# A change to a kernel

A Trainium2 kernel in raw Bass for eight cores. Each change is traced through the code before it is run; then its result is given, and at the end why.

## The inputs

From the reference program:

~~~python
kernel_name = 'mk_early_fusion_d1_tok_img256_r4_07d63d'
~~~

The reference program's inputs, by name, type and shape, before any split over the cores:

~~~text
x: float32 [8, 1, 1024, 64]
txt: float32 [8, 512, 64]
L0_tok_d_gamma_batched: float32 [1024, 1024]
L0_tok_Wq: float32 [64, 64]
L0_tok_bq: float32 [64]
L0_tok_Wk: float32 [64, 64]
L0_tok_bk: float32 [64]
L0_tok_Wv: float32 [64, 64]
L0_tok_bv: float32 [64]
L0_tok_Wo: float32 [64, 64]
L0_tok_bo: float32 [64]
L0_tok_prelu_a: float32 []
L0_attn_fw_norm: float32 [64]
L0_attn_fw_in_proj: float32 [256, 64]
L0_attn_fw_conv_w: float32 [128, 4]
L0_attn_fw_conv_b: float32 [128]
L0_attn_fw_x_proj: float32 [36, 128]
L0_attn_fw_dt_w: float32 [128, 4]
L0_attn_fw_dt_b: float32 [128]
L0_attn_fw_A_log: float32 [128, 16]
L0_attn_fw_D: float32 [128]
L0_attn_fw_out_proj: float32 [64, 128]
L0_attn_bw_norm: float32 [64]
L0_attn_bw_in_proj: float32 [256, 64]
L0_attn_bw_conv_w: float32 [128, 4]
L0_attn_bw_conv_b: float32 [128]
L0_attn_bw_x_proj: float32 [36, 128]
L0_attn_bw_dt_w: float32 [128, 4]
L0_attn_bw_dt_b: float32 [128]
L0_attn_bw_A_log: float32 [128, 16]
L0_attn_bw_D: float32 [128]
L0_attn_bw_out_proj: float32 [64, 128]
L0_ffn_attention_mask: float32 [8, 1, 1, 1024]
L0_ffn_wr: float32 [64, 1]
L0_ffn_br: float32 [1]
L0_ffn_w1: float32 [64, 256]
L0_ffn_b1: float32 [256]
L0_ffn_w2: float32 [256, 64]
L0_ffn_b2: float32 [64]
~~~

## The kernel

This version passes the check below. Parts that the changes do not touch are left out, as marked.

~~~python
from contextlib import ExitStack
import concourse.bass as bass
import concourse.mybir as mybir
from concourse.alu_op_type import AluOpType as ALU
F32 = mybir.dt.float32
BF16 = mybir.dt.bfloat16
ACT = mybir.ActivationFunctionType
AX_X = mybir.AxisListType.X
NCORES = 8
P = 128
DM = 64
TI, TX = 1024, 512
L = TI + TX
NT, NI = L // P, TI // P
DI = 128
NS = 16
RK = 4
CH = 512
NC = L // CH
TC = CH // P
HID = 4 * DM
KK = L // 2 - 1
EPS = 1e-5
TAPS = 4
UNITS = [(1, 2), (0, 0), (0, 1), (1, 1), (0, 2), (1, 0)]
NU = len(UNITS)
# ... lines 27 to 40 stand in the diff
def at_least(eng, sem, value):
    if value > 0:
        eng.wait_ge(sem, value)
def build(nc, T, out):
    with ExitStack() as ctx:
        def sb(name, shape, dt=F32):
            return ctx.enter_context(nc.sbuf_tensor(name, shape, dt))
        def sem(name):
            return ctx.enter_context(nc.semaphore(name))
        psum = ctx.enter_context(nc.psum_tensor("psum", [P, 8, 512], F32))
        bank = [psum[:, i, :] for i in range(8)]
        W = {}
        packs = {}
        for pname, pack in (("mix", PACK_MIX), ("ssm", PACK_SSM), ("ffn", PACK_FFN)):
            packs[pname] = sb(f"{pname}_weights", [P, width(pack)])
            o = 0
            for name, n in pack:
                W[name] = packs[pname][:, o:o + n]
                o += n
        ident = W["ident"]
# ... lines 61 to 68 stand in the diff
        q_ext = sb("q_ext", [P, TI])
        k_ext = sb("k_ext", [P, TI])
        v_all = sb("v_all", [P, NI, DM])
        mixed = sb("mixed", [P, 4, CH])
        r_t = sb("r_t", [P, 2, CH])
        y_bias = sb("y_bias", [P, TC, DM])
# ... lines 75 to 77 left out
        x_rms = sb("x_rms", [P, NC, TC, 2, DM])
        stat = sb("stat", [P, NC, 10, TC])
        S1, MEAN, VE, LOG, R0, NW, RSTD, VAR, RSTD2, R2 = range(10)
        x_pair = sb("x_pair", [P, L + 8])
        xc = sb("xc", [P, 2, L])
        sz = sb("sz", [P, 2, L])
# ... lines 84 to 107 stand in the diff
        stat3 = sb("stat3", [P, 10, NT])
        WT, Q = VAR, RSTD2
        row_sum = sb("row_sum", [P, 2, NT])
        threshold = sb("threshold", [P, NT])
        later = sb("later", [P, 1])
        ones_b = sb("ones_b", [P, P], BF16)
# ... lines 114 to 123 left out
        pick_done = sem("pick_filled")
        qk_mm, qk_copied = sem("qk_multiplied"), sem("qk_copied")
        v_mm = sem("v_multiplied")
        sc_mm, sc_mixed, ret_mm = sem("scores_multiplied"), sem("scores_mixed"), sem("retained_added")
# ... lines 128 to 131 left out
        xn_turned, xn_copied = sem("normed_turned"), sem("normed_copied")
        conv_mm, silu_done = sem("conv_multiplied"), sem("silu_done")
        raw_mm, rep_mm = sem("raw_delta_multiplied"), sem("bc_multiplied")
# ... lines 135 to 147 stand in the diff
        x_summed = sem("x_summed")
        turned3, xt_copied = sem("turned3"), sem("xl_turned_copied")
        row_mm, row_copied = sem("weight_row_multiplied"), sem("weight_row_copied")
# ... lines 151 to 157 left out
        def tiles(c):
            return slice(TC * c, TC * (c + 1))
        def cols(c):
            return slice(CH * c, CH * (c + 1))
# ... lines 162 to 183 stand in the diff
            other = c - 1 if d == 0 else c + 1
            return max(chunk_ready(x) for x in (c, other) if 0 <= x < NC)
        TURN_BANK = {0: 4, 1: 5, 2: 5}
# ... lines 187 to 193 stand in the diff
            sp.dma_start(packs["mix"][:, :], T["pack_mix"]).then_inc(mix_in, 16)
            for i in range(8):
                hh, s = i // 4, 2 * (i % 4)
# ... lines 197 to 213 stand in the diff
                    .then_inc(out_stored, 16)
            sp.wait_ge(out_stored, 32)
        @block.gpsimd
# ... lines 217 to 258 stand in the diff
            pool.wait_ge(x_summed, NC)
            pool.wait_ge(final, 5)
            g_.tensor_tensor(y_out[:, 0:TC, :], y_out[:, 0:TC, :], x_sum[:, 0:TC, :], ALU.add).then_inc(out_ready, 1)
        @block.scalar
        def _(act):
            a = nc.scalar
            act.dma_start(resid[:, NI:NT, :], T["txt"].rearrange("(t p) d -> p t d", p=P)).then_inc(txt_in, 16)
            act.dma_start(packs["ssm"][:, :], T["pack_ssm"]).then_inc(ssm_in, 16)
            act.dma_start(packs["ffn"][:, :], T["pack_ffn"]).then_inc(ffn_in, 16)
            nc.scalar.preload_act_table_set("natural_log_exp_and_others")
            for i in range(2):
                act.wait_ge(qk_mm, i + 1)
                a.activation(q_ext[:, cols(i)], bank[i][:, :], ACT.Copy)
                a.activation(k_ext[0:DM, cols(i)], bank[i][DM:P, :], ACT.Copy).then_inc(qk_copied, 1)
            act.wait_ge(v_mm, 1)
            a.activation(v_all[:, :, :], bank[2][:, :].rearrange("p (s d) -> p s d", s=NI), ACT.Copy).then_inc(qk_copied, 1)
            def retained(hh):
                act.wait_ge(ret_mm, NI * (hh + 1))
                a.activation(r_t[:, hh, :], bank[4 + hh][:, :], ACT.Copy).then_inc(ret_copied, 1)
            def roots(c):
                n = chunk_ready(c) - 1
                for k, (step, src) in enumerate(((6, VE), (13, R2))):
# ... lines 281 to 283 left out
                    a.activation(stat[:, c, R0, :], stat[:, c, LOG, :], ACT.Exp, scale=-0.5).then_inc(ln_exp, 1)
            def normed(c):
# ... lines 286 to 288 left out
                a.activation(x_pair[DM:P, 2 + CH * c:2 + CH * (c + 1)], bank[TURN_BANK[c]][DM:P, :], ACT.Copy).then_inc(xn_copied, 1)
            def silus(u):
                d, c = UNITS[u]
                act.wait_ge(conv_mm, 2 * u + 1)
                a.activation(xc[:, d, cols(c)], bank[CONV_BANK[u]][:, :], ACT.Silu, bias=W["conv_b"][:, d:d + 1]).then_inc(silu_done, 1)
                act.wait_ge(conv_mm, 2 * u + 2)
                a.activation(sz[:, d, cols(c)], bank[CONV_BANK[u] + 1][:, :], ACT.Silu).then_inc(silu_done, 1)
            def raw(u):
                d, _ = UNITS[u]
                act.wait_ge(raw_mm, u + 1)
# ... lines 299 to 337 stand in the diff
            retained(0)
            roots(0)
            retained(1)
# ... lines 341 to 345 left out
            for u in range(2, NU):
                silus(u)
            act.wait_ge(prep_v, 5)
# ... lines 349 to 356 stand in the diff
                a.activation(stat3[:, LOG, tiles(c)], stat3[:, VE, tiles(c)], ACT.Ln).then_inc(n3_log, 1)
                act.wait_ge(n3_log, m + 1)
                a.activation(stat3[:, R0, tiles(c)], stat3[:, LOG, tiles(c)], ACT.Exp, scale=-0.5).then_inc(n3_exp, 1)
            def turned(m):
                c = FINAL_ORDER[m]
                act.wait_ge(turned3, m + 1)
                for odd in range(2):
                    a.activation(xl_t[0:DM, cols(c)].rearrange("p (t o q) -> p t o q", o=2, q=P)[:, :, odd, :],
                                 SIDE[DM * odd:DM * (odd + 1), 0:2 * P].rearrange("p (t q) -> p t q", q=P),
                                 ACT.Copy).then_inc(xt_copied, 1)
            def weight_row(m):
# ... lines 368 to 387 stand in the diff
                    a.activation(hid[:, hg, cols(FINAL_ORDER[m])], bank[HID_BANKS[m] + hg][:, :], ACT.Gelu_apprx_tanh,
                                 bias=W["b_1"][:, hg:hg + 1]).then_inc(hid_done, 1)
            def ffn_out(m):
                c = FINAL_ORDER[m]
                act.wait_ge(ffn_mm, m + 1)
                for odd in range(2):
                    rows = slice(DM * odd, DM * (odd + 1))
# ... lines 395 to 414 left out
        def _(pe):
            t_ = nc.tensor
            def mm(o, lhsT, rhs, start=True, stop=True, **kw):
                return t_.matmul(o, lhsT, rhs, start=start, stop=stop, **kw)
# ... lines 419 to 421 left out
            for i in range(2):
                mm(bank[i][:, :], W["w_qk"], x_t[:, cols(i)]).then_inc(qk_mm, 1)
# ... lines 424 to 428 left out
            def score(j):
                hh, s = divmod(j, NI)
                at_least(pe, sc_mixed, j - 3)
                mm(bank[j % 4][:, :], k_ext[:, s * P:(s + 1) * P], q_ext[:, cols(hh)]).then_inc(sc_mm, 1)
            def retain(j):
                hh, s = divmod(j, NI)
                rows = slice(DM * (s % 2), DM * (s % 2) + DM)
                pe.wait_ge(sc_mixed, j + 1)
# ... lines 437 to 451 left out
            def conv(u):
# ... lines 453 to 456 left out
                at_least(pe, silu_done, 2 * max((w + 1 for w in range(u) if CONV_BANK[w] == CONV_BANK[u]), default=0))
                if 0 < CONV_BANK[u] + 1 < 4:
                    pe.wait_ge(sc_mixed, 2 * NI)
                mm(bank[CONV_BANK[u]][:, :], tap_w[:, d, 0, :], x_pair[:, o:o + CH], stop=False)
                mm(bank[CONV_BANK[u]][:, :], tap_w[:, d, 1, :], x_pair[:, o + 2:o + 2 + CH], start=False).then_inc(conv_mm, 1)
                mm(bank[CONV_BANK[u] + 1][:, :], gate_w[:, d, :], x_pair[:, at:at + CH]).then_inc(conv_mm, 1)
# ... lines 463 to 500 stand in the diff
                    if j % 2 == 0:
                        pe.wait_ge(gamma_in[j // 2], 16)
                    score(j)
# ... lines 504 to 518 left out
                if j == NI + 3:
                    mixer_out(0)
            mixer_out(1)
            turn(0)
            conv(1)
# ... lines 524 to 541 stand in the diff
                last.then_inc(turned3, 1)
            def router(m):
                pe.wait_ge(ffn_in, 16)
                pe.wait_ge(xt_copied, 2 * m + 2)
                mm(SIDE[:, :], W["w_r"], xl_t[:, cols(FINAL_ORDER[m])]).then_inc(row_mm, 1)
            def weight_columns(m):
                pe.wait_ge(row_copied, m + 1)
                for q in range(TC):
# ... lines 550 to 579 stand in the diff
                for hg in range(2):
                    mm(bank[HID_BANKS[m] + hg][:, :], W["w_1"][:, hg * P:(hg + 1) * P], xl_t[:, cols(FINAL_ORDER[m])])\
                        .then_inc(hid_mm, 1)
            def ffn_out(m):
                c = FINAL_ORDER[m]
                for hg in range(2):
                    pe.wait_ge(hid_done, 2 * m + hg + 1)
                    last = mm(bank[HID_BANKS[m]][:, :], W["w_2"][:, hg * P:(hg + 1) * P], hid[:, hg, cols(c)],
                              start=hg == 0, stop=hg == 1)
# ... lines 589 to 594 stand in the diff
            def ranks(k):
                j = COMPARE_ORDER[k]
                pe.wait_ge(compared, k + 1)
                for t in range(j, NT):
                    last = mm(bank[3][:, t:t + 1], higher[:, j, t * P:(t + 1) * P], ones_b[:, 0:1],
                              start=False, stop=k == NT - 1, skip_group_check=True)
# ... lines 601 to 622 left out
        def _(dve):
# ... lines 624 to 627 left out
            def mix(j):
# ... lines 629 to 632 left out
                v.tensor_tensor(mixed[:, j % 4, :], gamma[:, hh, s, :], bank[j % 4][:, :], ALU.mult).then_inc(sc_mixed, 1)
            def prelus(hh):
# ... lines 635 to 639 left out
                v.tensor_tensor(y_bias[:, :, :], y, bias, ALU.add).then_inc(prelu, 1)
                dve.wait_ge(prelu, n + 1)
                v.tensor_scalar(y_neg[:, :, :], y_bias[:, :, :], 0.0, W["slope"][:, 0:1], ALU.min, ALU.mult).then_inc(prelu, 1)
# ... lines 643 to 652 left out
            def norm(c):
# ... lines 654 to 676 left out
                for i, step in enumerate(steps):
# ... lines 678 to 680 left out
                    if i == 0 and c >= TI // CH:
                        dve.wait_ge(txt_in, 16)
                    if i == 6:
                        dve.wait_ge(ln_exp, 2 * n + 1)
                    if i == 14:
# ... lines 686 to 739 stand in the diff
                mix(j)
            dve.wait_ge(ssm_in, 16)
            for d in range(2):
                v.scalar_tensor_tensor(
                    tap_w[:, d, :, :],
                    W["in_x"][:, d * DI:(d + 1) * DI].rearrange("p (o c) -> p o c", o=1).to_broadcast([P, 2, DI]),
# ... lines 746 to 748 left out
                v.tensor_scalar(gate_w[:, d, :], W["in_z"][:, d * DI:(d + 1) * DI], W["norm"][:, d:d + 1], None,
                                ALU.mult).then_inc(prep_v, 1)
            dve.wait_ge(a_exp, 1)
            v.tensor_scalar(a_neg[:, :], a_neg[:, :], -1.0, None, ALU.mult).then_inc(prep_v, 1)
# ... lines 753 to 766 left out
            v.tensor_reduce(later[:, :], W["before"], AX_X, ALU.add).then_inc(thr, 1)
            dve.wait_ge(thr, 1)
            for j in range(NT):
                v.tensor_scalar(threshold[:, j:j + 1], later[:, :], -1.0, float(KK - (NT - 1 - j) * P),
                                ALU.mult, ALU.add).then_inc(thr, 1)
            v.memset(xl_t[DM:P, :], 1.0)
# ... lines 773 to 781 stand in the diff
                def st(k):
                    return stat3[:, k, tiles(c)]
                todo = [
                    lambda: v.tensor_reduce(st(S1), x, AX_X, ALU.add),
                    lambda: v.tensor_scalar(st(MEAN), st(S1), 1.0 / DM, None, ALU.mult),
                    lambda: v.tensor_tensor(y, x, over(st(MEAN), DM), ALU.subtract),
                    lambda: v.tensor_tensor(sq, y, y, ALU.mult),
                    lambda: v.tensor_reduce(st(VAR), sq, AX_X, ALU.add),
                    lambda: v.tensor_scalar(st(VE), st(VAR), 1.0 / DM, EPS, ALU.mult, ALU.add),
                    *newton(st, RSTD, VE),
                    lambda: v.tensor_tensor(y, y, over(st(RSTD), DM), ALU.mult),
                ]
                assert len(todo) == N3_OPS
                for i in steps:
                    at_least(dve, n3, N3_OPS * m + i)
                    if i == 0:
                        dve.wait_ge(added, max(k + 1 for k in range(NU) if UNITS[k][1] == c))
                    if i == 6:
                        dve.wait_ge(n3_exp, m + 1)
                    todo[i]().then_inc(n3, 1)
            def weight_column(m):
                dve.wait_ge(wcol_mm, m + 1)
                v.tensor_copy(stat3[:, WT, tiles(FINAL_ORDER[m])], SIDE[:, 0:TC]).then_inc(wcol_done, 1)
            def compare(j):
# ... lines 806 to 810 left out
                last = v.scalar_tensor_tensor(hi[:, lo:up], w_row[:, lo:up], w, W["before"], ALU.is_le, ALU.mult,
                                              accum_out=row_sum[:, 0, j:j + 1])
                if j < NT - 1:
                    last = v.tensor_scalar(hi[:, up:L], w_row[:, up:L], w, 0.0, ALU.is_le, ALU.add,
                                           accum_out=row_sum[:, 1, j:j + 1])
                last.then_inc(compared, 1)
            def last_gate():
                d, c = UNITS[NU - 1]
# ... lines 819 to 842 stand in the diff
            skip(NU - 1)
            last_gate()
# ... lines 845 to 858 left out
            dve.wait_ge(compared, NT)
            dve.wait_ge(thr, 1 + NT)
            q = st3(Q)
            v.tensor_tensor(q, row_sum[:, 0, :], threshold[:, :], ALU.add).then_inc(final, 1)
            dve.wait_ge(final, 1)
            v.tensor_tensor(q, q, row_sum[:, 1, :], ALU.add).then_inc(final, 1)
            dve.wait_ge(final, 2)
            dve.wait_ge(ranked, NT)
            v.tensor_tensor(q, bank[3][:, 0:NT], q, ALU.is_lt).then_inc(final, 1)
            dve.wait_ge(final, 3)
            v.tensor_tensor(q, q, st3(WT), ALU.mult).then_inc(final, 1)
            dve.wait_ge(final, 4)
            dve.wait_ge(y_turned, NC)
            for k, (lo, up) in enumerate(((0, 8), (8, NT))):
                v.tensor_tensor(y_out[:, lo:up, :], bank[4 + k][:, 0:(up - lo) * DM].rearrange("p (t d) -> p t d", d=DM),
                                over(q[:, lo:up], DM), ALU.mult).then_inc(final, 1)
            dve.wait_ge(final, 6)
            dve.wait_ge(x_summed, NC)
            v.tensor_tensor(y_out[:, TC:NT, :], y_out[:, TC:NT, :], x_sum[:, TC:NT, :], ALU.add).then_inc(final, 1)
def pack(layout, arrays):
    import numpy as np
    parts = []
# ... lines 881 to 883 left out
    return np.ascontiguousarray(np.concatenate(parts, axis=1))
def layouts(I):
# ... lines 886 to 890 left out
    def both(n):
        return [np.asarray(I[f"L0_attn_{d}_{n}"]) for d in ("fw", "bw")]
    def side(arrays):
        return np.concatenate(arrays, axis=1)
    def down(*arrays):
        return np.concatenate(arrays, axis=0)
# ... lines 897 to 903 stand in the diff
    A["w_o2"] = down(tok("Wo"), tok("Wo"))
    A["b_o"] = np.repeat(tok("bo")[None], P, axis=0)
    A["slope"] = np.repeat(tok("prelu_a").reshape(1, 1), P, axis=0)
    A["ident"] = eye
    A["in_x"] = side([down(w[0:DI].T, w[0:DI].T) for w in both("in_proj")])
    none = np.zeros((DM, DI), np.float32)
    A["in_z"] = side([down(none, w[DI:].T) if d == 0 else down(w[DI:].T, none) for d, w in enumerate(both("in_proj"))])
    taps = [w.T if d == 0 else w.T[::-1] for d, w in enumerate(both("conv_w"))]
# ... lines 912 to 925 stand in the diff
    A["b_2"] = col(np.concatenate([ffn("b2"), ffn("b2")]))
    A["w_r"] = np.repeat(down(ffn("wr"), ffn("br")[None]), P, axis=1)
    A["before"] = np.triu(np.ones((P, P), np.float32), 1)
    return {"pack_mix": pack(PACK_MIX, A), "pack_ssm": pack(PACK_SSM, A), "pack_ffn": pack(PACK_FFN, A)}
def kernel(**inputs):
# ... lines 931 to 938 left out
    T = {n: nc.dram_tensor(f"in_{n}", a.shape, F32, kind="ExternalInput").ap() for n, a in maps[0].items()}
# ... lines 940 to 944 left out
~~~

## The check

Each version is built for the chip and then run in the instruction-level simulator with its race detector on. The run must end, and the outputs must be finite and agree with the reference within bounds. A version can fail by a data race, a semaphore race, a deadlock, NaN or inf, wrong values, a read of memory that it has not written, or a refusal by the build. The simulator fills memory that was never written with NaN and refuses most reads of bytes that still belong to an earlier tile. The race detector takes semaphore waits and drains, with what follows from them, as order. Queue order serves between TensorE's matmuls and transposes, except in the row-tile case below; on another engine it does not order a compute instruction's write after an earlier compute instruction's read, whatever the distance. It also counts as data races, when nothing orders them, two engines on one PSUM bank and 32-partition quadrant, reads included; two matmuls from different row tiles of one tiling mode into one bank and quadrant; and two Pool instructions in which different Q7 cores both read or both write the same 16 partitions, the cores being counted from each operand's start partition. A wait on an engine's compute instruction covers its earlier compute instructions. Most reads of SBUF or PSUM bytes last written under another tensor's name are refused, padding included.

## Change 1, to the kernel above

~~~diff
--- before.py
+++ after.py
@@ -27,14 +27,11 @@
 NORM_ORDER = [2, 0, 1]
 FINAL_ORDER = [1, 2, 0]
 HID_BANKS, EARLY_RANKS = [0, 2, 0], 2
-GS = 4
-GC = 2
-NG = NS // GS
-SEG = CH + 1
+TPC, NSTRIP, PAIRS = 16, 4, 8
 PACK_MIX = [("w_qk", 2 * DM), ("w_v", DM), ("w_o2", DM), ("b_o", DM), ("slope", 1), ("ident", P)]
-PACK_SSM = [("in_x", 2 * DI), ("conv_w", 2 * 2 * DI), ("norm", 2), ("in_z", 2 * DI), ("bc_rep", 2 * 96),
-            ("xp_dt", 2 * DI), ("dt_w", 2 * DI), ("out_w", 2 * DM), ("a_log", 2 * NS), ("conv_b", 2),
-            ("dt_b", 2), ("skip_d", 2), ("fold", 32), ("part_mask", 2)]
+PACK_SSM = [("in_x", 2 * DI), ("conv_w", 2 * 2 * DI), ("norm", 2), ("in_z", 2 * DI), ("bc", 2 * 2 * NS),
+            ("xp_dt", 2 * DI), ("dt_w", 2 * DI), ("out_w", 2 * DM), ("a_log", 2 * TPC), ("conv_b", 2),
+            ("dt_b", 2), ("skip_d", 2), ("fold", 32), ("gather", 4 * 32)]
 PACK_FFN = [("w_1", HID), ("b_1", 2), ("w_2", 2 * P), ("b_2", 1), ("w_r", P), ("before", P)]
 def width(pack):
     return sum(n for _, n in pack)
@@ -61,8 +58,9 @@
         tap_w = sb("tap_w", [P, 2, 2, DI])
         gate_w = sb("gate_w", [P, 2, DI])
         delta_w = sb("delta_w", [DI, 2, DI])
-        a_neg = sb("a_neg", [DI, 2 * NS])
-        pick = sb("pick", [96, 2 * NS, P], BF16)
+        a_neg = sb("a_neg", [P, 2 * TPC])
+        pick = sb("pick", [P, 32, NS])
+        bc_w = sb("bc_w", [P, 2, 2, P])
         resid = sb("resid", [P, NT, DM])
         x_t = sb("x_t", [P, TI])
         gamma = sb("gamma", [P, 2, NI, CH])
@@ -84,24 +82,21 @@
         delta = sb("delta", [P, 2, CH])
         soft = sb("soft", [P, CH])
         du = sb("du", [P, 2, CH])
-        parts = sb("parts", [96, 2, CH], BF16)
-        high = sb("high", [96, 2, CH], BF16)
-        rest = sb("rest", [96, CH])
-        states = sb("states", [P, 3, 2, GS * SEG + 1])
-        decay, drive, h = (states[:, i, :, :] for i in range(3))
-        carry = sb("carry", [P, 2, NS])
-        c_all, y_part = (gamma[:, i, :, :].rearrange("p (s k) t -> p s k t", s=2) for i in range(2))
+        b_all = sb("b_all", [P, 2, CH])
+        c_all = sb("c_all", [P, 2, CH])
+        h_back = sb("h_back", [P, TPC * CH])
+        h = [gamma[:, :, :, :].rearrange("p h s t -> p (h s) t"),
+             h_back[:, :].rearrange("p (k t) -> p k t", k=TPC)]
+        drive = sb("drive", [P, 2, 2, CH])
+        y_part = sb("y_part", [P, 4, 2, CH])
         y_gate = sb("y_gate", [P, CH])
-        c_row = sb("c_row", [2 * NS, 2, CH])
-        c_dram = nc.dram_tensor("c_rows", (NU, NS, CH), F32, kind="Internal").ap()
         def carve(flat, *sizes):
             at = [sum(sizes[:i]) for i in range(len(sizes))]
             return [flat[:, o:o + n] for o, n in zip(at, sizes)]
         hid, y_t = carve(gamma[:, :, :, :].rearrange("p h s t -> p (h s t)"), 2 * L, L // 2)
         w_row, xl_t = x_pair[:, 0:L], mixed[:, :, :].rearrange("p r t -> p (r t)")[:, 0:L]
         hid = hid.rearrange("p (g t) -> p g t", g=2)
-        higher, = carve(states[:, :, :, :].rearrange("p b s t -> p (b s t)"), NT * L // 2)
-        higher = higher.bitcast(BF16).rearrange("p (j t) -> p j t", j=NT)
+        higher = sb("higher", [P, NT * L // 2])[:, :].bitcast(BF16).rearrange("p (j t) -> p j t", j=NT)
         xl, sq3 = (b[:, :, :, :].rearrange("p c t d -> p (c t) d") for b in (x_mid, x_sq))
         x_sum, y_out = (b.rearrange("p (t d) -> p t d", t=NT) for b in
                         carve(x_rms[:, :, :, :, :].rearrange("p c t a d -> p (c t a d)"), *[NT * DM] * 2))
@@ -135,13 +130,10 @@
         abs_done, relu_done = sem("abs_done"), sem("relu_done")
         sexp_done, slog_done = sem("soft_exp_done"), sem("soft_log_done")
         delta_done, du_done = sem("delta_done"), sem("du_done")
-        part1, rest_done, part2, parts_done = sem("part1"), sem("rest_done"), sem("part2"), sem("parts_done")
-        c_row_done, c_stored = sem("c_row_copied"), sem("c_row_stored")
-        c_in = [sem(f"c_in{i}") for i in range(2)]
-        b_mm, c_mm, c_copied = sem("b_spread"), sem("c_spread"), sem("c_copied")
+        b_copied, c_copied, c_mm = sem("b_copied"), sem("c_copied"), sem("c_multiplied")
+        dl_mm, du_mm = sem("delta_spread"), sem("du_spread")
         decay_done, drive_done = sem("decay_done"), sem("drive_done")
-        carry_in, scanned, carry_out = sem("carry_in"), sem("scanned"), sem("carry_out")
-        part_done, state_added = sem("c_product"), sem("state_added")
+        scanned, part_done, state_added = sem("scanned"), sem("c_product"), sem("state_added")
         skip_done, gated, out_mm, added = sem("skip_added"), sem("gated"), sem("out_multiplied"), sem("out_added")
         n3 = sem("norm3_step")
         n3_log, n3_exp = sem("norm3_log"), sem("norm3_exp")
@@ -162,22 +154,12 @@
         def over(ap, n):
             t = ap.shape[1]
             return ap.rearrange("p (t o) -> p t o", o=1).to_broadcast([P, t, n])
-        def seg_data(buf, slot):
-            return buf[:, slot, 1:1 + GS * SEG].rearrange("p (k t) -> p k t", k=GS)[:, :, 0:CH]
-        def seg_set(buf, slot, d):
-            o = 0 if d == 0 else SEG
-            if d == 0:
-                return buf[:, slot, 0:GS * SEG].rearrange("p (k t) -> p k t", k=GS)[:, :, 0:1]
-            return buf[:, slot, 1:1 + GS * SEG].rearrange("p (k t) -> p k t", k=GS)[:, :, CH:CH + 1]
-        def seg_end(buf, slot, d):
-            o = CH - 1 if d == 0 else 0
-            return buf[:, slot, 1:1 + GS * SEG].rearrange("p (k t) -> p k t", k=GS)[:, :, o:o + 1]
-        def seg_all(buf, slot, d):
-            if d == 0:
-                return buf[:, slot, 0:GS * SEG]
-            return buf[:, slot, GS * SEG:0:-1]
-        def group(u, g):
-            return NG * u + g
+        def pair(u, j):
+            return PAIRS * u + j
+        def unit_before(u):
+            d, c = UNITS[u]
+            before = c - 1 if d == 0 else c + 1
+            return UNITS.index((d, before)) if 0 <= before < NC else None
         def chunk_ready(c):
             return NORM_ORDER.index(c) + 1
         def needs(d, c):
@@ -187,7 +169,8 @@
         CONV_BANK = [6, 0, 2, 4, 6, 0]
         COMPARE_ORDER = [*range(TC, NT), *range(TC)]
         PRELU_OPS, LN_OPS, N3_OPS = 3, 20, 11
-        B_BANK, C_BANK, Y_BANK, SIDE = 0, bank[4], 5, bank[7]
+        DL_BANK, DU_BANK, Y_BANK, SIDE = 0, 4, bank[6], bank[7]
+        LAST_OUT = bank[5]
         @block.sync
         def _(sp):
             sp.dma_start(x_t[0:DM, :], T["x_t"]).then_inc(x_in, 16)
@@ -197,17 +180,6 @@
                 sp.dma_start(gamma[:, hh, s:s + 2, :],
                              T["gamma_t"][s * P:(s + 2) * P, cols(hh)].rearrange("(s p) t -> p s t", p=P))\
                     .then_inc(gamma_in[i], 16)
-            for u in range(NU):
-                sp.wait_ge(c_row_done, u + 1)
-                sp.dma_start(c_dram[u], c_row[NS:2 * NS, u % 2, :]).then_inc(c_stored, 16)
-                sp.wait_ge(c_stored, 16 * (u + 1))
-                for g in range(NG):
-                    G = group(u, g)
-                    at_least(sp, part_done, 2 * (G - 1))
-                    if G == 0:
-                        sp.wait_ge(sc_mixed, 2 * NI)
-                    rows = c_dram[u, GS * g + GC:GS * (g + 1), :].rearrange("(o k) t -> o k t", o=1)
-                    sp.dma_start(c_all[:, G % 2, GC:GS, :], rows.to_broadcast([P, GS - GC, CH])).then_inc(c_in[G % 2], 16)
             for lo, up, ready, value in ((TC, NT, final, 7), (0, TC, out_ready, 1)):
                 sp.wait_ge(ready, value)
                 sp.dma_start(out[lo * P:up * P, :].rearrange("(t p) d -> p t d", p=P), y_out[:, lo:up, :])\
@@ -217,42 +189,41 @@
         def _(pool):
             g_ = nc.gpsimd
             g_.memset(x_pair[:, :], 0.0)
-            g_.memset(decay[:, :, ::SEG], 0.0)
-            g_.memset(carry[:, :, :], 0.0)
             g_.memset(zero_b[:, :], 0.0)
             g_.memset(ones_b[:, :], 1.0).then_inc(pool_fills, 1)
-            def split(u):
-                pool.wait_ge(rest_done, u + 1)
-                g_.tensor_tensor(high[:, u % 2, :], rest[:, :], W["part_mask"][0:96, 1:2].to_broadcast([96, CH]),
-                                 ALU.mult).then_inc(part2, 1)
-                pool.wait_ge(part2, u + 1)
-                at_least(pool, c_mm, NG * GC * (u - 1))
-                at_least(pool, b_mm, NS * (u - 1))
-                g_.tensor_tensor(parts[:, u % 2, :], rest[:, :], high[:, u % 2, :], ALU.subtract).then_inc(parts_done, 1)
-            def c_product(u, g):
-                G = group(u, g)
-                pool.wait_ge(scanned, G + 1)
-                for i in range(2):
-                    two = slice(2 * i, 2 * i + 2)
-                    if i == 0:
-                        pool.wait_ge(c_copied, GC * (G + 1))
-                    else:
-                        pool.wait_ge(c_in[G % 2], 16 * (G // 2 + 1))
-                    at_least(pool, state_added, GS * (G - 2) + 2 * i + 2)
-                    g_.tensor_tensor(y_part[:, G % 2, two, :], seg_data(h, G % 2)[:, two, :], c_all[:, G % 2, two, :],
-                                     ALU.mult).then_inc(part_done, 1)
+            def finish_delta(u):
+                pool.wait_ge(slog_done, u + 1)
+                pool.wait_ge(relu_done, u + 1)
+                g_.tensor_tensor(delta[:, u % 2, :], delta[:, u % 2, :], soft[:, :], ALU.add).then_inc(delta_done, 1)
+            def delta_x(u):
+                d, c = UNITS[u]
+                pool.wait_ge(delta_done, u + 1)
+                pool.wait_ge(silu_done, 2 * u + 1)
+                at_least(pool, du_mm, 2 * pair(u - 1, 0))
+                g_.tensor_tensor(du[:, u % 2, :], delta[:, u % 2, :], xc[:, d, cols(c)], ALU.mult).then_inc(du_done, 1)
+            def c_product(u, j):
+                J, (d, _) = pair(u, j), UNITS[u]
+                pool.wait_ge(scanned, 2 * J + 2)
+                pool.wait_ge(c_copied, u + 1)
+                at_least(pool, state_added, 2 * (J - 3))
+                g_.tensor_tensor(y_part[:, J % 4, :, :], h[d][:, 2 * j:2 * j + 2, :],
+                                 c_all[:, u % 2, :].rearrange("p (o t) -> p o t", o=1).to_broadcast([P, 2, CH]),
+                                 ALU.mult).then_inc(part_done, 1)
             def gate(u):
                 d, c = UNITS[u]
                 pool.wait_ge(skip_done, u + 1)
                 g_.tensor_tensor(y_gate[:, :], y_gate[:, :], sz[:, d, cols(c)], ALU.mult).then_inc(gated, 1)
-            split(0)
+            finish_delta(0)
+            delta_x(0)
             for u in range(NU):
-                for g in range(NG):
-                    c_product(u, g)
-                    if g == 1 and u + 1 < NU:
-                        split(u + 1)
-                    if g == 2 and u > 0:
+                for j in range(PAIRS):
+                    c_product(u, j)
+                    if j == 2 and u + 1 < NU:
+                        finish_delta(u + 1)
+                    if j == 3 and u > 0:
                         gate(u - 1)
+                    if j == 4 and u + 1 < NU:
+                        delta_x(u + 1)
             for m, c in enumerate(FINAL_ORDER):
                 pool.wait_ge(n3, N3_OPS * (m + 1))
                 g_.tensor_tensor(x_sum[:, tiles(c), :], resid[:, tiles(c), :], xl[:, tiles(c), :], ALU.add).then_inc(x_summed, 1)
@@ -299,39 +270,40 @@
                 at_least(act, delta_done, u)
                 a.activation(soft[:, :], SIDE[:, :], ACT.Abs, bias=W["dt_b"][:, d:d + 1]).then_inc(abs_done, 1)
                 at_least(act, du_done, u - 1)
+                at_least(act, dl_mm, 2 * pair(u - 1, 0))
                 a.activation(delta[:, u % 2, :], SIDE[:, :], ACT.Relu, bias=W["dt_b"][:, d:d + 1]).then_inc(relu_done, 1)
             def softplus(u):
                 act.wait_ge(abs_done, u + 1)
                 a.activation(soft[:, :], soft[:, :], ACT.Exp, scale=-1.0).then_inc(sexp_done, 1)
                 act.wait_ge(sexp_done, u + 1)
                 a.activation(soft[:, :], soft[:, :], ACT.Ln, bias=1.0).then_inc(slog_done, 1)
-            def first_part(u):
+            def b_copy(u):
                 act.wait_ge(rep_mm, u + 1)
-                at_least(act, parts_done, u - 1)
-                at_least(act, c_stored, 16 * (u - 1))
-                a.activation(c_row[:, u % 2, :], SIDE[0:2 * NS, :], ACT.Copy).then_inc(c_row_done, 1)
-                a.activation(high[:, u % 2, :], SIDE[0:96, :], ACT.Copy, scale=W["part_mask"][0:96, 0:1]).then_inc(part1, 1)
-            def decays(u, g):
-                G, (d, _) = group(u, g), UNITS[u]
-                if g == 0:
-                    act.wait_ge(delta_done, u + 1)
-                at_least(act, scanned, G - 1)
-                for k in range(GS):
-                    n = GS * g + k
-                    a.activation(seg_data(decay, G % 2)[:, k, :], delta[:, u % 2, :], ACT.Exp,
-                                 scale=a_neg[:, d * NS + n:d * NS + n + 1]).then_inc(decay_done, 1)
-            def c_copies(u, g):
-                G = group(u, g)
-                at_least(act, part_done, 2 * (G - 2) + 1)
-                for k in range(GC):
-                    act.wait_ge(c_mm, GC * G + k + 1)
-                    a.activation(c_all[:, G % 2, k, :], C_BANK[:, :], ACT.Copy).then_inc(c_copied, 1)
+                at_least(act, drive_done, pair(u - 1, 0))
+                a.activation(b_all[:, u % 2, :], SIDE[:, :], ACT.Copy).then_inc(b_copied, 1)
+            def c_copy(u):
+                act.wait_ge(c_mm, u + 1)
+                at_least(act, part_done, pair(u - 1, 0))
+                a.activation(c_all[:, u % 2, :], SIDE[:, :], ACT.Copy).then_inc(c_copied, 1)
+            def decays(J):
+                u, j = divmod(J, PAIRS)
+                d, _ = UNITS[u]
+                for i in range(2):
+                    act.wait_ge(dl_mm, 2 * J + i + 1)
+                    o, n = bank[DL_BANK + 2 * (J % 2) + i], d * TPC + 2 * j + i
+                    a.activation(o[:, :], o[:, :], ACT.Exp, scale=a_neg[:, n:n + 1]).then_inc(decay_done, 1)
             act.wait_ge(pool_fills, 1)
             roots(2)
             normed(2)
             act.wait_ge(ssm_in, 16)
-            a.activation(pick[:, :, :], W["fold"][0:96, :].rearrange("p (m o) -> p m o", o=1).to_broadcast([96, 2 * NS, P]),
+            a.activation(pick[:, :, :], W["fold"].rearrange("p (m o) -> p m o", o=1).to_broadcast([P, 32, NS]),
                          ACT.Copy).then_inc(pick_done, 1)
+            for d in range(2):
+                for k in range(2):
+                    o = (2 * d + k) * NS
+                    a.activation(bc_w[:, d, k, :].rearrange("p (o n) -> p o n", o=8),
+                                 W["bc"][:, o:o + NS].rearrange("p (o n) -> p o n", o=1).to_broadcast([P, 8, NS]),
+                                 ACT.Copy).then_inc(pick_done, 1)
             a.activation(a_neg[:, :], W["a_log"], ACT.Exp).then_inc(a_exp, 1)
             act.wait_ge(prep_mm, 1)
             a.activation(delta_w[:, :, :], bank[7][:, 0:2 * DI].rearrange("p (d c) -> p d c", d=2), ACT.Copy).then_inc(prep_a, 1)
@@ -349,8 +321,10 @@
             nc.scalar.preload_act_table_set("natural_log_exp_and_others")
             raw(0)
             softplus(0)
-            first_part(0)
-            decays(0, 0)
+            b_copy(0)
+            c_copy(0)
+            decays(0)
+            decays(1)
             def root3(m):
                 c = FINAL_ORDER[m]
                 act.wait_ge(n3, N3_OPS * m + 6)
@@ -368,20 +342,20 @@
                 act.wait_ge(row_mm, m + 1)
                 a.activation(w_row[:, cols(FINAL_ORDER[m])], SIDE[:, :], ACT.Copy).then_inc(row_copied, 1)
             for u in range(NU):
-                for g in range(NG):
-                    if u == NU - 1 and g == 3:
+                for j in range(PAIRS):
+                    if u == NU - 1 and j == 6:
                         root3(0)
-                    if g + 1 < NG:
-                        decays(u, g + 1)
-                    elif u + 1 < NU:
-                        decays(u + 1, 0)
-                    c_copies(u, g)
+                    if pair(u, j) + 2 < NU * PAIRS:
+                        decays(pair(u, j) + 2)
                     if u + 1 < NU:
-                        if g == 0:
+                        if j == 0:
                             raw(u + 1)
+                        if j == 1:
                             softplus(u + 1)
-                        if g == 1:
-                            first_part(u + 1)
+                        if j == 2:
+                            b_copy(u + 1)
+                        if j == 3:
+                            c_copy(u + 1)
             def hidden(m):
                 for hg in range(2):
                     act.wait_ge(hid_mm, 2 * m + hg + 1)
@@ -463,38 +437,53 @@
             def raw_delta(u):
                 d, c = UNITS[u]
                 pe.wait_ge(silu_done, 2 * u + 1)
-                at_least(pe, rest_done, u)
+                at_least(pe, c_copied, u)
+                at_least(pe, added, u - 1)
                 mm(SIDE[:, :], delta_w[:, d, :], xc[:, d, cols(c)]).then_inc(raw_mm, 1)
-            def rep(u):
+            def b_rows(u):
                 d, c = UNITS[u]
                 pe.wait_ge(relu_done, u + 1)
-                mm(SIDE[0:96, :], W["bc_rep"][:, d * 96:(d + 1) * 96], xc[:, d, cols(c)]).then_inc(rep_mm, 1)
+                mm(SIDE[:, :], bc_w[:, d, 0, :], xc[:, d, cols(c)]).then_inc(rep_mm, 1)
+            def c_rows(u):
+                d, c = UNITS[u]
+                pe.wait_ge(b_copied, u + 1)
+                mm(SIDE[:, :], bc_w[:, d, 1, :], xc[:, d, cols(c)]).then_inc(c_mm, 1)
             def project(u):
                 d, _ = UNITS[u]
                 pe.wait_ge(gated, u + 1)
-                o = bank[Y_BANK + u % 2]
+                if u < NU - 1:
+                    pe.wait_ge(c_copied, min(u + 3, NU))
+                    o = SIDE
+                else:
+                    pe.wait_ge(drive_done, NU * PAIRS)
+                    o = LAST_OUT
                 for i in range(TC):
                     last = mm(o[:, i * DM:(i + 1) * DM], y_gate[:, i * P:(i + 1) * P], W["out_w"][:, d * DM:(d + 1) * DM])
                 last.then_inc(out_mm, 1)
-            def spread_b(i):
-                u, n = divmod(i, NS)
-                if n == 0:
-                    pe.wait_ge(parts_done, u + 1)
-                at_least(pe, drive_done, i // 2 - 1)
-                mm(bank[B_BANK + i % 4][:, :], pick[:, n, :], parts[:, u % 2, :]).then_inc(b_mm, 1)
-            def spread_c(G, k):
-                u, n = divmod(GS * G + k, NS)
-                at_least(pe, c_copied, GC * G + k)
-                mm(C_BANK[:, :], pick[:, NS + n, :], parts[:, u % 2, :]).then_inc(c_mm, 1)
-            def add_state(i):
-                u, n = divmod(i, NS)
-                G = i // GS
-                if n == 0:
-                    at_least(pe, added, u - 1)
-                if i % 2 == 0:
-                    pe.wait_ge(part_done, i // 2 + 1)
-                mm(bank[Y_BANK + u % 2][:, :], ident, y_part[:, G % 2, i % GS, :], start=n == 0, stop=n == NS - 1)\
-                    .then_inc(state_added, 1)
+            def strip(J, i):
+                return (2 * J + i) % NSTRIP
+            def spread(o, J, i, data):
+                k = 2 * (J % PAIRS) + i
+                rows = slice(32 * strip(J, i), 32 * strip(J, i) + 32)
+                kk = k // NSTRIP
+                return mm(o[:, :], pick[rows, 8 * kk:8 * kk + 8, :].rearrange("p m n -> p (m n)"), data[rows, :])
+            def spread_delta(J, i):
+                u = J // PAIRS
+                pe.wait_ge(delta_done, u + 1)
+                at_least(pe, scanned, 2 * (J - 2) + i + 1)
+                spread(bank[DL_BANK + 2 * (J % 2) + i], J, i, delta[:, u % 2, :]).then_inc(dl_mm, 1)
+            def spread_du(J, i):
+                u = J // PAIRS
+                pe.wait_ge(du_done, u + 1)
+                at_least(pe, drive_done, J)
+                spread(bank[DU_BANK + i], J, i, du[:, u % 2, :]).then_inc(du_mm, 1)
+            def add_state(J, i):
+                u, j = divmod(J, PAIRS)
+                kk, s = (2 * j + i) // NSTRIP, strip(J, i)
+                at_least(pe, skip_done, u)
+                pe.wait_ge(part_done, J + 1)
+                mm(Y_BANK[32 * s:32 * s + 32, :], W["gather"][:, 32 * kk:32 * kk + 32], y_part[:, J % 4, i, :],
+                   start=kk == 0, stop=kk == 3).then_inc(state_added, 1)
             LAST = 2 * NI + 2
             for j in range(LAST):
                 if j < 2 * NI:
@@ -524,18 +513,26 @@
             turn(1)
             for u in range(2, NU):
                 conv(u)
+            pe.wait_ge(pick_done, 5)
             pe.wait_ge(silu_done, 2 * 5)
             raw_delta(0)
-            rep(0)
-            pe.wait_ge(pick_done, 1)
+            b_rows(0)
+            c_rows(0)
             pe.wait_ge(silu_done, 2 * NU)
-            for i in range(4):
-                spread_b(i)
+            for i in range(2):
+                spread_delta(0, i)
+            for i in range(2):
+                spread_du(0, i)
+            for i in range(2):
+                spread_delta(1, i)
+            for J in (1, 2):
+                for i in range(2):
+                    spread_du(J, i)
             def turn3(m):
                 c = FINAL_ORDER[m]
                 pe.wait_ge(n3, N3_OPS * (m + 1))
                 at_least(pe, wcol_done, m)
-                pe.wait_ge(rest_done, NU)
+                pe.wait_ge(added, NU - 1)
                 for q in range(2):
                     t = TC * c + 2 * q
                     last = t_.transpose(SIDE[:, q * P:(q + 1) * P], xl[:, t:t + 2, :].rearrange("p t d -> p (t d)"), ident)
@@ -550,30 +547,33 @@
                     t = TC * FINAL_ORDER[m] + q
                     last = t_.transpose(SIDE[:, q:q + P], w_row[:, t * P:(t + 1) * P], ident)
                 last.then_inc(wcol_mm, 1)
-            LAG = 7
-            for i in range(NU * NS + LAG):
-                if i < NU * NS:
-                    u, n = divmod(i, NS)
-                    if n % GS % 2 == 0:
-                        spread_c(i // GS, n % GS // 2)
-                    if i + 4 < NU * NS:
-                        spread_b(i + 4)
-                    if n == 0 and u + 1 < NU:
+            END = NU * PAIRS
+            for J in range(END):
+                u, j = divmod(J, PAIRS)
+                if J + 2 < END:
+                    for i in range(2):
+                        spread_delta(J + 2, i)
+                        if J + 3 < END:
+                            spread_du(J + 3, i)
+                if J % 2 == 0 and J > 0:
+                    for k in (J - 2, J - 1):
+                        for i in range(2):
+                            add_state(k, i)
+                if u + 1 < NU:
+                    if j == 0:
                         raw_delta(u + 1)
-                    if n == 4 and u + 1 < NU:
-                        rep(u + 1)
-                    if n == 2 and u > 1:
-                        project(u - 2)
-                if i == NU * NS + 2:
-                    turn3(0)
-                if i == NU * NS + 3:
-                    project(NU - 2)
-                if i == NU * NS + 4:
-                    router(0)
-                if i == NU * NS + 6:
-                    weight_columns(0)
-                if i >= LAG:
-                    add_state(i - LAG)
+                    if j == 1:
+                        b_rows(u + 1)
+                    if j == 2:
+                        c_rows(u + 1)
+                if j == 5 and u > 0:
+                    project(u - 1)
+            for k in (END - 2, END - 1):
+                for i in range(2):
+                    add_state(k, i)
+            turn3(0)
+            router(0)
+            weight_columns(0)
             def hidden(m):
                 at_least(pe, y_t_done, m - 1)
                 at_least(pe, hid_done, 2 * (m - 1))
@@ -589,6 +589,7 @@
                 last.then_inc(ffn_mm, 1)
             def turn_out(m):
                 pe.wait_ge(y_t_done, m + 1)
+                pe.wait_ge(added, NU)
                 for t in range(TC * FINAL_ORDER[m], TC * (FINAL_ORDER[m] + 1), 2):
                     last = t_.transpose(bank[4 + t // 8][:, t % 8 * DM:(t % 8 + 2) * DM], y_t[:, t * DM:(t + 2) * DM], ident)
                 last.then_inc(y_turned, 1)
@@ -686,54 +687,39 @@
                         dve.wait_ge(ln_exp, 2 * n + 2)
                     step().then_inc(ln, 1)
                     yield i
-            def finish_delta(u):
-                dve.wait_ge(slog_done, u + 1)
-                dve.wait_ge(relu_done, u + 1)
-                v.tensor_tensor(delta[:, u % 2, :], delta[:, u % 2, :], soft[:, :], ALU.add).then_inc(delta_done, 1)
-            def delta_x(u):
+            def products(J):
+                u = J // PAIRS
+                dve.wait_ge(b_copied, u + 1)
+                dve.wait_ge(du_mm, 2 * J + 2)
+                v.tensor_tensor(drive[:, J % 2, :, :], psum[:, DU_BANK:DU_BANK + 2, :],
+                                b_all[:, u % 2, :].rearrange("p (o t) -> p o t", o=1).to_broadcast([P, 2, CH]),
+                                ALU.mult).then_inc(drive_done, 1)
+            def scans(J):
+                u, j = divmod(J, PAIRS)
                 d, c = UNITS[u]
-                dve.wait_ge(delta_done, u + 1)
-                dve.wait_ge(silu_done, 2 * u + 1)
-                v.tensor_tensor(du[:, u % 2, :], delta[:, u % 2, :], xc[:, d, cols(c)], ALU.mult).then_inc(du_done, 1)
-            def less_first(u):
-                dve.wait_ge(part1, u + 1)
-                at_least(dve, parts_done, u)
-                v.tensor_tensor(rest[:, :], SIDE[0:96, :], high[:, u % 2, :], ALU.subtract).then_inc(rest_done, 1)
-            def products(u, g):
-                G = group(u, g)
-                for i in range(GS // 2):
-                    dve.wait_ge(du_done, u + 1)
-                    dve.wait_ge(b_mm, GS * G + 2 * i + 2)
-                    v.tensor_tensor(seg_data(drive, G % 2)[:, 2 * i:2 * i + 2, :],
-                                    du[:, u % 2, :].rearrange("p (o t) -> p o t", o=1).to_broadcast([P, 2, CH]),
-                                    psum[:, B_BANK + 2 * i:B_BANK + 2 * i + 2, :], ALU.mult).then_inc(drive_done, 1)
-            def scan(u, g):
-                G, (d, c) = group(u, g), UNITS[u]
-                before = c - 1 if d == 0 else c + 1
-                if 0 <= before < NC:
-                    dve.wait_ge(carry_out, group(UNITS.index((d, before)), g) + 1)
-                left = carry[:, d, GS * g:GS * (g + 1)].rearrange("p (k o) -> p k o", o=1)
-                v.tensor_copy(seg_set(drive, G % 2, d), left).then_inc(carry_in, 1)
-                dve.wait_ge(carry_in, G + 1)
-                dve.wait_ge(drive_done, GS // 2 * (G + 1))
-                dve.wait_ge(decay_done, GS * (G + 1))
-                at_least(dve, part_done, 2 * (G - 1))
-                v.tensor_tensor_scan(seg_all(h, G % 2, d), seg_all(decay, G % 2, d), seg_all(drive, G % 2, d),
-                                     0.0, ALU.mult, ALU.add).then_inc(scanned, 1)
-                dve.wait_ge(scanned, G + 1)
-                v.tensor_copy(left, seg_end(h, G % 2, d)).then_inc(carry_out, 1)
+                before = unit_before(u)
+                way, end = (slice(None), CH - 1) if d == 0 else (slice(None, None, -1), 0)
+                for i in range(2):
+                    o = h[d][:, 2 * j + i, :]
+                    if before is not None:
+                        dve.wait_ge(scanned, 2 * pair(before, j) + i + 1)
+                        dve.wait_ge(part_done, pair(before, j) + 1)
+                    dve.wait_ge(drive_done, J + 1)
+                    dve.wait_ge(decay_done, 2 * J + i + 1)
+                    v.tensor_tensor_scan(o[:, way], bank[DL_BANK + 2 * (J % 2) + i][:, way], drive[:, J % 2, i, way],
+                                         0.0 if before is None else o[:, end:end + 1], ALU.mult, ALU.add).then_inc(scanned, 1)
             def skip(u):
                 d, c = UNITS[u]
-                dve.wait_ge(state_added, NS * (u + 1))
+                dve.wait_ge(state_added, TPC * (u + 1))
                 at_least(dve, out_mm, u)
-                v.scalar_tensor_tensor(y_gate[:, :], xc[:, d, cols(c)], W["skip_d"][:, d:d + 1], bank[Y_BANK + u % 2][:, :],
+                v.scalar_tensor_tensor(y_gate[:, :], xc[:, d, cols(c)], W["skip_d"][:, d:d + 1], Y_BANK[:, :],
                                        ALU.mult, ALU.add).then_inc(skip_done, 1)
             def add_out(u):
                 _, c = UNITS[u]
                 dve.wait_ge(out_mm, u + 1)
                 at_least(dve, added, u)
-                x = resid[:, tiles(c), :]
-                v.tensor_tensor(x, x, bank[Y_BANK + u % 2][:, 0:TC * DM].rearrange("p (t d) -> p t d", t=TC), ALU.add).then_inc(added, 1)
+                x, o = resid[:, tiles(c), :], SIDE if u < NU - 1 else LAST_OUT
+                v.tensor_tensor(x, x, o[:, 0:TC * DM].rearrange("p (t d) -> p t d", t=TC), ALU.add).then_inc(added, 1)
             for _ in norm(2):
                 pass
             for j in range(3):
@@ -773,9 +759,6 @@
             dve.wait_ge(ln, LN_OPS * NC)
             dve.wait_ge(pool_fills, 1)
             dve.wait_ge(prep_v, 5)
-            finish_delta(0)
-            delta_x(0)
-            less_first(0)
             def norm3(m, steps):
                 c = FINAL_ORDER[m]
                 x, y, sq = resid[:, tiles(c), :], xl[:, tiles(c), :], sq3[:, tiles(c), :]
@@ -819,24 +802,21 @@
                 dve.wait_ge(skip_done, NU)
                 v.tensor_tensor(y_gate[:, :], y_gate[:, :], sz[:, d, cols(c)], ALU.mult).then_inc(gated, 1)
             BEFORE_ROOT, AFTER_ROOT = range(6), range(6, N3_OPS)
-            for u in range(NU):
-                for g in range(NG):
-                    products(u, g)
-                    if g == 2 and u + 1 < NU:
-                        less_first(u + 1)
-                    if g == 2 and u > 0:
-                        skip(u - 1)
-                    if u == NU - 1 and g == 3:
-                        norm3(0, AFTER_ROOT)
-                    scan(u, g)
-                    if g == 0 and u > 1:
-                        add_out(u - 2)
-                    if g == 1 and u + 1 < NU:
-                        finish_delta(u + 1)
-                        delta_x(u + 1)
-                    if u == NU - 1 and g == 1:
-                        norm3(0, BEFORE_ROOT)
-            add_out(NU - 2)
+            END = NU * PAIRS
+            products(0)
+            for J in range(END):
+                u, j = divmod(J, PAIRS)
+                if J + 1 < END:
+                    products(J + 1)
+                if u == NU - 1 and j == 7:
+                    norm3(0, AFTER_ROOT)
+                scans(J)
+                if u > 0 and j == 2:
+                    skip(u - 1)
+                if u > 0 and j == 6:
+                    add_out(u - 1)
+                if u == NU - 1 and j == 5:
+                    norm3(0, BEFORE_ROOT)
             norm3(1, BEFORE_ROOT)
             weight_column(0)
             norm3(1, AFTER_ROOT)
@@ -897,7 +877,7 @@
     def col(a):
         return a.reshape(-1, 1)
     eye = np.eye(P, dtype=np.float32)
-    rows = np.arange(96)
+    rows = np.arange(P)
     A = {}
     A["w_qk"] = down(side([tok("Wq"), tok("Wk")]), side([tok("bq")[None], tok("bk")[None]]))
     A["w_v"] = down(tok("Wv"), tok("bv")[None])
@@ -912,14 +892,14 @@
     A["conv_w"] = side([down(np.repeat(t[2 * p][None], DM, axis=0), np.repeat(t[2 * p + 1][None], DM, axis=0))
                         for t in taps for p in range(2)])
     A["norm"] = side([down(col(w), col(w)) for w in both("norm")])
-    A["bc_rep"] = side([side([w[RK:].T] * 3) for w in both("x_proj")])
+    A["bc"] = side([w[RK:].T for w in both("x_proj")])
     A["xp_dt"] = side([w[0:RK] for w in both("x_proj")])
     A["dt_w"] = side([w.T for w in both("dt_w")])
     A["out_w"] = side([w.T for w in both("out_proj")])
-    A["a_log"] = side(both("A_log"))
+    A["a_log"] = side([a.reshape(NSTRIP, 4, 8, NS).transpose(2, 3, 1, 0).reshape(P, TPC) for a in both("A_log")])
     A["conv_b"], A["dt_b"], A["skip_d"] = (side([col(w) for w in both(n)]) for n in ("conv_b", "dt_b", "D"))
     A["fold"] = (rows[:, None] % 32 == np.arange(32)[None]).astype(np.float32)
-    A["part_mask"] = np.stack([rows >= 32, rows >= 64], axis=1).astype(np.float32)
+    A["gather"] = (np.arange(4 * 32)[None] % 32 == 8 * (np.arange(4 * 32)[None] // 32) + rows[:, None] // NS).astype(np.float32)
     A["w_1"] = ffn("w1")
     A["b_1"] = ffn("b1").reshape(2, P).T
     A["w_2"] = side([w for half in ffn("w2").reshape(2, P, DM) for w in (half, half)])
~~~

### Trace

1. The diff, hunk by hunk.
- Constants: GS/GC/NG/SEG go; TPC=16, NSTRIP=4, PAIRS=8 come. In PACK_SSM, "bc_rep" 192 becomes "bc" 64 and "part_mask" 2 becomes "gather" 128.
- Weights in SBUF: `a_neg` becomes [P,32], `pick` becomes fp32 [P,32,16], and `bc_w` [P,2,2,P] is new.
- Buffers: `parts`, `high`, `rest`, `states`, `carry`, `c_row`, `c_dram` go. `b_all`, `c_all`, `h_back`, `drive`, `y_part` are real tensors, `h[0]` aliases `gamma`, and `higher` gets its own tensor.
- Semaphores: split and carry semaphores go; `b_copied`, `dl_mm`, `du_mm` come.
- Helpers and banks: `pair`, `unit_before`; DL banks 0-3, DU banks 4-5, Y bank 6, SIDE 7, LAST_OUT bank 5.
- SP: the C-row DMA loop goes.
- Pool: `finish_delta`, `delta_x` and pairwise `c_product`.
- ACT: `b_copy`, `c_copy`, in-place `decays` in PSUM.
- PE: `spread_delta`, `spread_du`, column-tiled `add_state`, new loop order.
- DVE: `products`, per-row `scans`, new `skip`/`add_out` order.
- Host: "bc", "a_log", "gather" layouts.

2. Does the space still hold? Every `sb` goes through `ctx.enter_context(nc.sbuf_tensor(...))` in one ExitStack, so all tensors live at once. Removed bytes per partition: old `pick` 32·128·2 = 8192; `parts` 2048; `high` 2048; `rest` 2048; `states` 3·2·2053·4 = 49272; `carry` 128; `c_row` 4096. The sum is 67832. Shapes of 96 or 32 partitions still take those bytes on all partitions.

Added: `pick` 32·16·4 = 2048; `bc_w` 2048; `b_all` 4096; `c_all` 4096; `h_back` 16·512·4 = 32768; `drive` 8192; `y_part` 4·2·512·4 = 16384; `higher` 12·1536//2 = 9216 words = 36864. The sum is 106496. Net growth is 38664 bytes, less 8 for the ssm pack. Growth is large, so the total must be formed.

3. The total after the change, bytes per partition, from printed shapes.
- Packs: mix 449 words = 1796; ssm 1928 words = 7712; ffn 771 words = 3084. Subtotal 12592.
- `tap_w` 2048, `gate_w` 1024, `delta_w` 1024, `a_neg` 128, `pick` 2048, `bc_w` 2048: 20912.
- `resid` 3072, `x_t` 4096, `gamma` 2·8·512·4 = 32768: 60848.
- `q_ext` 4096, `k_ext` 4096, `v_all` 2048, `mixed` 8192, `r_t` 4096, `y_bias` 1024: 84400.
- `x_rms` 6144, `stat` 480, `x_pair` 6176, `xc` 12288, `sz` 12288: 121776.
- `delta` 4096, `soft` 2048, `du` 4096, `b_all` 4096, `c_all` 4096: 140208.
- `h_back` 32768, `drive` 8192, `y_part` 16384, `y_gate` 2048: 199600.
- `higher` 36864: 236464.
- `stat3` 480, `row_sum` 96, `threshold` 48, `later` 4, `ones_b` 256: 237348.
Lines 75-77, which hold `y_neg`, `x_mid` and `x_sq`, are left out and counted as zero here; they can only add.

4. Is 237348 over the limit? The Trainium skill's SBUF page gives 224 KiB active = 229376 bytes per partition, and about 208 KiB = 212992 usable after the descriptor scratch. The printed tensors alone exceed the first by 7972 bytes and the second by 24356.

Does the count contradict the passing version? The same printed list before is 237348 − 38656 = 198692, plus about 7 KiB for `y_neg`, `x_mid` and `x_sq`, near 205860. That fits 212992, so the accounting agrees with a passing kernel. The old `higher` cost nothing, because it was carved from `states` (12318 words against 9216 needed); the new line allocates it: `higher = sb("higher", [P, NT * L // 2])`. `h[0]` reuses `gamma`, which is already counted once, and `hid`, `y_t`, `w_row`, `xl_t`, `x_sum`, `y_out` are aliases and were not counted. The sum therefore does not double-count. Allocation fails while the kernel is built.

5. Remaining places. Row tiles: `spread` uses K=32 at strip (2J+i)%4. For delta the bank is 2·(J%2)+i, equal to the strip, so each bank always sees one row tile. For du the bank is 4+i: J=0 gives strips 0,1 and J=1 gives strips 2,3, so row tiles alternate on a bank. `at_least(pe, drive_done, J)` makes J's matmul wait for products(J−1), which waited `du_mm >= 2J`. That orders the two row tiles.

6. `add_state` writes `Y_BANK[32*s:32*s+32, :]` with K=128, M=32. Each strip is its own quadrant, and kk runs 0..3 within a unit, so `start=kk == 0` clears only that strip's quadrant. Unit u's start waits `skip_done >= u`, after the DVE read. This closes.

7. Deadlock? Before the PE loop, `spread_du(2)` needs drive_done 2, from products(1) in DVE trip J=0 ahead of scans(0); its du_mm 4 is already issued. In trip J, `spread_du(J+3,0)` needs products(J+2), issued in DVE trip J+1 after scans(J). Scans(J) needs decays(J), issued by ACT at trip J−2, and dl_mm 2J+2, issued earlier. At the unit border, trip j=5 needs `du_done` of u+1: Pool's delta_x comes at j=4 after c_product(u,4), which needs only scanned. `project(u-1)` at j=5 needs gated, from Pool at j=3, from skip at DVE j=2, from the states issued at j=0. No cycle appears.

8. Operand legality. Scans take decay from PSUM, drive from SBUF and a pointer scalar from SBUF: one PSUM tensor input. `products` takes one PSUM and one SBUF input. Pool's operands are all SBUF. `decays` writes PSUM in fp32. `o[:, end:end+1]` was written by the earlier unit's scan, with `scanned` and `part_done` waits ahead. These are sound.

9. Weighing: steps 5 to 8 yield nothing that comes before the space fault, and execution faults would come later anyway. Steps 2 to 4 show a printed lower bound above even the active partition size, certain on every schedule. The forecast is that the build refuses the kernel for lack of SBUF space, on the tensors `h_back`, `y_part` and the separate `higher`.

Verdict before the run: the build refuses it (chance of passing: 3 in 100).

### Result

The version was refused by the build.

~~~text
AssertionError: ran out of SBUF while allocating tensor higher (dt.float32[128, 9216]); need 36864B, have 6016B (base=223328, top=229344)
  line 921, in kernel: build(nc, T, out)
  line 99, in build: higher = sb("higher", [P, NT * L // 2])[:, :].bitcast(BF16).rearrange("p (j t) -> p j t", j=NT)
  line 44, in sb: return ctx.enter_context(nc.sbuf_tensor(name, shape, dt))
~~~

## Trying a fix

Steps 2 to 4 found it: `higher` needs its own 36864B while 6016B remain between base=223328 and top=229344. A repair can alias dead bytes again. `h_back` and `y_part` together give 12288 words for 9216. Also mended: `raw_delta`'s cyclic `added` wait, and `products` rewriting `drive` unordered.

~~~diff
--- before.py
+++ after.py
@@ -85,9 +85,9 @@
         b_all = sb("b_all", [P, 2, CH])
         c_all = sb("c_all", [P, 2, CH])
-        h_back = sb("h_back", [P, TPC * CH])
+        h_back = sb("h_back", [P, (TPC + 8) * CH])
         h = [gamma[:, :, :, :].rearrange("p h s t -> p (h s) t"),
-             h_back[:, :].rearrange("p (k t) -> p k t", k=TPC)]
+             h_back[:, 0:TPC * CH].rearrange("p (k t) -> p k t", k=TPC)]
         drive = sb("drive", [P, 2, 2, CH])
-        y_part = sb("y_part", [P, 4, 2, CH])
+        y_part = h_back[:, TPC * CH:(TPC + 8) * CH].rearrange("p (j i t) -> p j i t", j=4, i=2)
         y_gate = sb("y_gate", [P, CH])
         def carve(flat, *sizes):
@@ -97,5 +97,5 @@
         w_row, xl_t = x_pair[:, 0:L], mixed[:, :, :].rearrange("p r t -> p (r t)")[:, 0:L]
         hid = hid.rearrange("p (g t) -> p g t", g=2)
-        higher = sb("higher", [P, NT * L // 2])[:, :].bitcast(BF16).rearrange("p (j t) -> p j t", j=NT)
+        higher = h_back[:, 0:NT * L // 2].bitcast(BF16).rearrange("p (j t) -> p j t", j=NT)
         xl, sq3 = (b[:, :, :, :].rearrange("p c t d -> p (c t) d") for b in (x_mid, x_sq))
         x_sum, y_out = (b.rearrange("p (t d) -> p t d", t=NT) for b in
@@ -439,5 +439,5 @@
                 pe.wait_ge(silu_done, 2 * u + 1)
                 at_least(pe, c_copied, u)
-                at_least(pe, added, u - 1)
+                at_least(pe, added, u - 2)
                 mm(SIDE[:, :], delta_w[:, d, :], xc[:, d, cols(c)]).then_inc(raw_mm, 1)
             def b_rows(u):
@@ -692,4 +692,5 @@
                 dve.wait_ge(b_copied, u + 1)
                 dve.wait_ge(du_mm, 2 * J + 2)
+                at_least(dve, scanned, 2 * (J - 1))
                 v.tensor_tensor(drive[:, J % 2, :, :], psum[:, DU_BANK:DU_BANK + 2, :],
                                 b_all[:, u % 2, :].rearrange("p (o t) -> p o t", o=1).to_broadcast([P, 2, CH]),
~~~

`skip(NU - 1)` waits for all 96 `state_added`, which covers every scan, Pool product and read of `y_part` before the comparisons, likely in the left-out lines, write `higher`. `raw_delta(2)` no longer waits for `project(0)`, which follows it on the same queue; `added` at u - 2 still covers earlier readers of SIDE. The `scanned` wait orders reuse of `drive`. Left-out tensors should fit in 6016 bytes. Interleaved groups in `Y_BANK` and the tail's order remain risks. Chance of passing: 70 in 100.

The patched version passed the check.

The run confirms that the build now accepts the layout and that the whole check passes; the patched version was not run on a chip. The patch cures the shortage and gives up separate tensors for `y_part` and `higher`. The combined tensor takes the 49152 bytes of the former `h_back` and `y_part`, so 6016 bytes are free at the point where `higher` was allocated, and the tensors declared after it come out of them. The hunks on `added` and `scanned` were not tested alone, so no run shows either fault; both rest on reading the code. The forecast guessed at left-out lines for the comparisons and remaining tensors, and said so.

## Why change 1 failed

Every `sb` enters one ExitStack, so a tensor's bytes are never freed for a later one. The rule that decides is the capacity in the build's message, taken with that allocation in the code. Before the change, `higher` was carved out of `states`, 3·2·2053 = 12318 words, and cost nothing of its own. That aliasing protected the passing kernel.

On a chip. The build refuses this version, so no program exists and nothing reaches a chip.

The trace in hindsight. The forecast was right, by the real cause. Steps 2 to 4 decided it; their sums recompute, and the message settles the limit. Lines 75-77 were left out, and step 3 said so; it did not say that `zero_b`, whose allocation is not printed either, is also uncounted, which can only add.

Step 7, "No cycle appears", is false: at u=1, j=0 `raw_delta(2)` waits for `added` 1, which needs `project(0)`, queued behind it on PE at j=5. PE would stop there (not run without the mended wait). The words that `c_product(u,4)` "needs only scanned" are false too: it also waits for `c_copied` and `state_added`, though neither of these closes a cycle.

Step 8, "These are sound", holds for operand legality but overlooks the reuse of `drive`. `products(J)` rewrites `drive[:, J % 2]`, read by `scans(J-2)`, whose completion is `scanned` 2(J-1). Its `du_mm` wait implies only `scanned` 2(J-2), so a write-after-read race is likely; the patched version adds the missing wait, and no run tested its absence. Step 9 holds as written, because the refusal by the build comes before any execution fault.

To carry over. When a change adds or enlarges an SBUF tensor, or gives a formerly carved view its own, sum all tensors that live at once against the usable bytes, with the descriptor scratch taken off. Then keep tracing: for each new wait, find whether its producer, or anything that the producer needs, is queued behind the wait on the same engine.
